# A change to a kernel

A Trainium2 kernel in raw Bass. Each change is traced through the code before it is run; then its result is given, and at the end why.

## The inputs

From the reference program:

~~~python
kernel_name = 'mk_hybrid_d1_jaxref_r4_e774d6'
~~~

The reference program's inputs, by name, type and shape:

~~~text
L0_attn_a_x: float32 [8, 2048, 256]
L0_attn_a_in_proj_w: float32 [512, 256]
L0_attn_a_sel_proj_w: float32 [2072, 256]
L0_attn_a_out_proj_w: float32 [256, 512]
L0_attn_a_A_log: float32 [8]
L0_attn_a_dt_bias: float32 [8]
L0_attn_a_rms_weight: float32 [512]
L0_attn_b_in_w: float32 [256, 768]
L0_attn_b_in_b: float32 [768]
L0_attn_b_short_w: float32 [768, 3]
L0_attn_b_short_b: float32 [768]
L0_attn_b_mlp_w1: float32 [3, 64]
L0_attn_b_mlp_b1: float32 [64]
L0_attn_b_mlp_w2: float32 [64, 64]
L0_attn_b_mlp_b2: float32 [64]
L0_attn_b_mlp_w3: float32 [64, 64]
L0_attn_b_mlp_b3: float32 [64]
L0_attn_b_mlp_wo: float32 [64, 256]
L0_attn_b_freq: float32 [1, 64]
L0_attn_b_filt_bias: float32 [256]
L0_attn_b_out_w: float32 [256, 256]
L0_attn_b_out_b: float32 [256]
L0_ffn_W_r: float32 [256, 256]
L0_ffn_W_k: float32 [256, 256]
L0_ffn_W_v: float32 [256, 256]
L0_ffn_mu_r: float32 [256]
L0_ffn_mu_k: float32 [256]
~~~

## The kernel

This version passes the check below. Parts that the changes do not touch are left out, as marked.

~~~python
import numpy as np
import concourse.bass as bass
from concourse import mybir
from collections import namedtuple
from contextlib import ExitStack
F32 = mybir.dt.float32
F32R = mybir.dt.float32r
ALU = mybir.AluOpType
ACT = mybir.ActivationFunctionType
BATCH, SEQ, DIM = 8, 2048, 256
HEADS, HEAD_U, STATE = 8, 64, 128
TOK = 128
CHUNKS = SEQ // TOK
TILES = BATCH * CHUNKS
COLS = TILES * HEADS
KT = DIM // 128
GROUP = 4
# ... lines 18 to 25 stand in the diff
TWO_PI_LO = float(2.0 * np.pi - 6.28125)
SIN_LIMIT = 3.1415925
def wait(eng, sem, value):
    if isinstance(value, int) and value <= 0:
        return
    eng.wait_ge(sem, value)
def over(ap, n):
    return ap.unsqueeze(len(ap.shape)).broadcast_to(list(ap.shape) + [n])
def normalise_tokens(nc, ctx, t):
    sb = lambda name, shape, dt=F32: ctx.enter_context(nc.sbuf_tensor(name, shape, dt))
    ps = lambda name, shape, dt=F32: ctx.enter_context(nc.psum_tensor(name, shape, dt))
    sem = lambda name: ctx.enter_context(nc.semaphore(name))
    w_scal = sb("w_scal", [128, KT, 32])
    R, GROUPS, LAGS, PEELED = 4, TILES // 4, 4, 2
    xg = [sb(f"xg{u}", [128, 4, DIM]) for u in range(R)]
    two = lambda name, shape: [sb(f"{name}{p}", shape) for p in range(2)]
# ... lines 42 to 66 left out
    with nc.Block() as block:
        @block.sync
        def _(sp):
            sp.wait_ge(consts, 1)
            sp.dma_start(w_scal[:, :, 0:24], t["w_scal"].rearrange("(k p) n -> p k n", p=128)).then_inc(w_in, 16)
# ... lines 72 to 99 left out
            g_.tensor_tensor(t["bound"][:, :], t["upto"][:, :], t["ident"][:, :], ALU.subtract)
            pool.drain()
            g_.tensor_scalar(t["bound"][:, :], t["bound"][:, :], BEYOND, None, ALU.mult)
            pool.drain()
            g_.tensor_tensor(t["bound"][:, :], t["bound"][:, :], t["ident"][:, :], ALU.add)
# ... lines 105 to 141 left out
        def _(pe):
# ... lines 143 to 162 left out
            def scalars_over(n, g, v):
# ... lines 164 to 166 left out
                nc.tensor.transpose(p_sc[p][:, :, :].rearrange("p q n -> p (q n)"), scT[p][:, :], t["ident"][:, :]).then_inc(scal_ready, 1)
# ... lines 168 to 173 left out
        def _(act):
# ... lines 175 to 185 left out
            def take_rows(n, g, v):
# ... lines 187 to 189 left out
                nc.scalar.copy(scT[p][:, :], p_scT[p][:, :]).then_inc(rows_taken, 1)
# ... lines 191 to 194 left out
            for p in range(2):
                act.wait_ge(xt_out[p], 16 * GROUPS // 2)
def scan_and_filter(nc, ctx, t):
    sb = lambda name, shape, dt=F32: ctx.enter_context(nc.sbuf_tensor(name, shape, dt))
    sem = lambda name: ctx.enter_context(nc.semaphore(name))
    HALF = SEQ // 2
    params = sb("params_all", [128, TILES, P_ALL])
# ... lines 202 to 208 stand in the diff
    params_flat = params[:, :, :].rearrange("p t n -> p (t n)")
    pos = params_flat[0:3, 0:SEQ]
    w1, w2, w3, wo = sb("mlp_w1", [3, FILT]), sb("mlp_w2", [128, FILT]), sb("mlp_w3", [128, FILT]), sb("mlp_wo", [128, DIM])
    freq_b = sb("freq_b", [128, 4])
    h, r, m = sb("mlp_h", [128, HALF]), sb("mlp_r", [128, HALF]), sb("mlp_m", [128, HALF])
    taps = sb("taps", [128, KT, TOK - 1 + SEQ])
# ... lines 215 to 217 left out
    pp = [ctx.enter_context(nc.psum_tensor(f"p_sp{k}", [128, COLS], F32)) for k in range(3)]
    ph = ctx.enter_context(nc.psum_tensor("p_mlp", [128, HALF], F32))
    names = "small_in weights_in weights_hi weights_done scan_dve scan_act scan_pe layer_out reduced sine taps_out stored".split()
    DT, LOGS, OMD, ANGLES, TURNED, PARAMS = range(1, 7)
    SOFT, EL, EXPS, SINES = range(1, 5)
    CUMULATED, SUMS, ROWS = range(1, 4)
    s = {n: sem("sf_" + n) for n in names}
    as3 = lambda ap: ap.rearrange("p (t h) -> p t h", h=HEADS)
    col = lambda at: params[:, :, at:at + HEADS]
    w_u, w_bc, in_w = t["w_u_sb"], t["w_bc_sb"], t["in_w_sb"]
    LAYERS = ((w1, pos), (w2, h), (w3, h))
    outs = ((ph, 0, 0), (pp[0], 0, 1), (pp[1], 1, 0), (pp[2], 1, 1))
    with nc.Block() as block:
        @block.sync
        def _(sp):
            by_k = lambda name: t[name].rearrange("(k p) n -> p k n", p=128)
            sp.dma_start(dt_bias[:, :], t["dt_bias"].partition_broadcast(128)).then_inc(s["small_in"], 16)
            sp.dma_start(a_neg[:, :], t["A_log"].partition_broadcast(128)).then_inc(s["small_in"], 16)
            sp.dma_start(pos, t["pos"]).then_inc(s["small_in"], 16)
            sp.dma_start(w1[:, :], t["mlp_w1"]).then_inc(s["small_in"], 16)
            for half in range(2):
                rows = slice(half * FILT, (half + 1) * FILT)
                for dst, src in ((w2, "mlp_w2"), (w3, "mlp_w3"), (wo, "mlp_wo"), (freq_b, "freq_b")):
                    sp.dma_start(dst[rows, :], t[src]).then_inc(s["small_in"], 16)
            for dst, src in ((raw_bc, by_k("w_bc")), (raw_u, by_k("w_u")), (raw_in, by_k("in_w")),
# ... lines 243 to 245 left out
                sp.dma_start(dst, src).then_inc(s["weights_in"], 16)
            sp.wait_ge(s["weights_done"], 1)
            for k in range(KT):
                sp.dma_start(taps[:, k, TOK - 1:], t["decay"][k * 128:(k + 1) * 128, :]).then_inc(s["weights_in"], 16)
# ... lines 250 to 259 stand in the diff
            w_out, rms_w, mu, mu_rest = t["w_out_sb"], t["rms_w_sb"], t["mu_sb"], t["mu_rest_sb"]
# ... lines 261 to 267 stand in the diff
            for k in range(4):
                g_.tensor_scalar(w_out[:, k, :], w_out[:, k, :], rms_w[:, k:k + 1], None, ALU.mult)
# ... lines 270 to 277 left out
            for n, (raw, (hi, lo)) in enumerate(((raw_bc, w_bc), (raw_u, w_u), (raw_in, in_w))):
                pool.wait_ge(s["weights_hi"], n + 1)
                for k in range(KT):
# ... lines 281 to 286 stand in the diff
            v_ = nc.vector
            scal = t["scal"]
# ... lines 289 to 309 left out
            v_.scalar_tensor_tensor(out=arr["m"][:, :], in0=arr["dt"][:, :], scalar=-1.0, in1=arr["dt"][:, :],
                                    op0=ALU.mult, op1=ALU.max).then_inc(s["scan_dve"], 1)
            reduce_layer(0)
            dve.wait_ge(s["scan_act"], SOFT)
# ... lines 314 to 318 left out
            v_.reciprocal(arr["m2"][:, :], arr["e2"][:, :])
            v_.tensor_tensor(as3(arr["dth"][:, :]), as3(arr["dt"][:, :]), scal[:, :, 16:24], ALU.mult)
            v_.tensor_tensor(as3(arr["a"][:, :]), as3(arr["dt"][:, :]),
                             a_neg[:, :].unsqueeze(1).broadcast_to([128, TILES, HEADS]), ALU.mult)
# ... lines 323 to 329 stand in the diff
            reduce_layer(1)
            dve.wait_ge(s["scan_pe"], CUMULATED)
            off4 = off.rearrange("p (b c h) -> p b c h", b=BATCH, c=CHUNKS)
# ... lines 333 to 341 left out
            dve.drain().then_inc(s["scan_dve"], 1)
            for shift, dst in ((0.0, turn), (0.25, arr["m"][:, :])):
# ... lines 344 to 354 left out
                if shift:
                    v_.tensor_scalar(dst, dst, 2.0 * np.pi * shift, None, ALU.add)
                    dve.drain()
                v_.tensor_scalar(dst, dst, SIN_LIMIT, -SIN_LIMIT, ALU.min, ALU.max)
# ... lines 359 to 366 stand in the diff
            v_.reciprocal(arr["e1"][:, :], arr["e2"][:, :])
            dve.drain()
            v_.scalar_tensor_tensor(out=col(P_RHO), in0=as3(arr["gam"][:, :]), scalar=TINY, in1=as3(arr["e1"][:, :]), op0=ALU.max, op1=ALU.mult)
            dve.wait_ge(s["scan_act"], SINES)
            pair = params[:, :, P_SIN:P_SIN + 16].rearrange("p t (h s) -> p t h s", s=2)
            v_.tensor_copy(col(P_COS), as3(arr["dt"][:, :]))
# ... lines 373 to 378 stand in the diff
            dve.drain().then_inc(s["scan_dve"], 1)
            reduce_layer(2)
# ... lines 381 to 387 left out
        def _(act):
            s_ = nc.scalar
            act.wait_ge(s["scan_dve"], DT)
# ... lines 391 to 396 left out
            act.drain().then_inc(s["scan_act"], 1)
            act.wait_ge(s["reduced"], 1)
            s_.activation(h[:, :], r[:, :], ACT.Sin).then_inc(s["sine"], 1)
            act.wait_ge(s["weights_in"], 16 * 11)
            for raw, (hi, lo) in ((raw_bc, w_bc), (raw_u, w_u), (raw_in, in_w)):
                s_.copy(hi[:, :, :], raw).then_inc(s["weights_hi"], 1)
            act.wait_ge(s["reduced"], 2)
# ... lines 404 to 416 stand in the diff
            s_.activation(arr["dt"][:, :], arr["m"][:, :], ACT.Sin)
            act.drain().then_inc(s["scan_act"], 1)
            act.wait_ge(s["reduced"], 3)
            s_.activation(h[:, :], r[:, :], ACT.Sin).then_inc(s["sine"], 1)
        @block.tensor
        def _(pe):
            mm = nc.tensor.matmul
            def filter_layer(layer):
                w, src = LAYERS[layer]
# ... lines 426 to 438 left out
            pe.wait_ge(s["scan_dve"], LOGS)
# ... lines 440 to 443 left out
            pe.wait_ge(s["scan_dve"], OMD)
# ... lines 445 to 450 left out
            pe.wait_ge(s["scan_dve"], ANGLES)
            for q in range(2):
                c = slice(q * 512, (q + 1) * 512)
                mm(pp[0][:, c], t["upto"][:, :], arr["a"][:, c], start=True, stop=True)
                mm(pp[1][:, c], t["after"][:, :], arr["a"][:, c], start=True, stop=True)
# ... lines 456 to 463 stand in the diff
            for bank, k, half in outs:
                rows = slice(half * FILT, (half + 1) * FILT)
                for q in range(2):
                    c = slice(q * 512, (q + 1) * 512)
                    last = mm(bank[:, c], wo[rows, k * 128:(k + 1) * 128], h[rows, c], start=True, stop=True)
                last.then_inc(s["layer_out"], 1)
def mixer_and_first_ffn(nc, ctx, t):
# ... lines 471 to 481 stand in the diff
    two = lambda name, shape, dt=F32: [sb(f"{name}{p}", shape, dt) for p in range(2)]
    xnT_raw = two("xnT_raw", [128, KT, TOK])
    xnT = [two(f"xnT{p}", [128, KT, TOK], F32R) for p in range(2)]
    par = two("par", [128, QUAD, P_ALL])
# ... lines 486 to 492 stand in the diff
    y_sq, half_sum, y_sum, ms_eps, y_rstd = sb("y_sq", [128, 512]), sb("half_sum", [128, 256]), sb("y_sum", [128, 128]), sb("ms_eps", [128, 1]), sb("y_rstd", [128, 1])
    x = two("x_quad", [128, QUAD, DIM])
    xn = {n: sb(f"xn_{n}", [128, QUAD, DIM]) for n in (1, 2)}
# ... lines 496 to 499 left out
    k_sq, gate = sb("k_sq", [128, KT, SPAN]), sb("gate", [128, QUAD, DIM])
    x2T = two("x2T", [128, KT, SPAN], F32R)
    conv, vx = sb("conv", [128, 6, SPAN]), sb("vx", [128, KT, SPAN])
    up_last, up_kept, up_before, halo, halo_more = (sb(n, [128, 6, 2]) for n in ("up_last", "up_kept", "up_before", "halo", "halo_more"))
# ... lines 504 to 515 stand in the diff
                               "residual2", "rstd2", "norm2", "x2n_over", "x2_hi", "x2_lo", "load_xnT0", "load_xnT1", "load_el0", "load_el1"), 2)
    PER_QUAD |= dict.fromkeys(BY_GROUP, 2 * QUAD)
    PER_QUAD |= dict.fromkeys(("widen", "took", "taps"), 6)
    def wait_for(eng, step, i):
        if step[:-1] in BY_GROUP:
            step, i = step[:-1], 2 * i + int(step[-1])
        each = 16 if step.startswith(("load", "store")) else 1
        wait(eng, s[step], min(i + 1, PER_QUAD.get(step, QUAD) * QUADS) * each if isinstance(i, int) else (i + 1) * each)
    def wait_loaded(eng, what, w):
        wait(eng, s[f"{what}{w.p}"], 16 * ((w.n - w.p) // 2 + 1) if isinstance(w.n, int) else 8 * (w.n + (2 - w.p)))
# ... lines 526 to 536 left out
    def bank_read(eng, uses, key, n):
        at = [name for name, _, _, _ in uses].index(key)
        if isinstance(n, int):
            for m, (_, reader, each, off) in enumerate(uses):
                wait_for(eng, reader, each * (n - (0 if m < at else 1)) + off)
        else:
            _, reader, each, off = uses[at - 1]
            wait_for(eng, reader, each * n + (off - (0 if at else each)))
    BC = "bc"
    heads = lambda ap: ap.rearrange("p (h n) -> p h n", h=GROUP)
# ... lines 547 to 549 left out
    of_group = lambda at, w, g: par[w.p][:, w.q, at + g * GROUP:at + (g + 1) * GROUP]
# ... lines 551 to 554 left out
            def tile(q, lag, step, *args):
                i = QUAD * n + q - lag
                if 0 <= i < TILES:
                    step(i, Place(i // QUAD, i % QUAD, i // QUAD % 2), *args)
            def quad(lag, step, *args):
                if 0 <= n - lag < QUADS:
                    step(n - lag, (n - lag) % 2, *args)
            body(tile, quad, n)
    with nc.Block() as block:
        @block.sync
        def _(sp):
            at = lambda n: n if isinstance(n, int) else sp.snap(n)
# ... lines 567 to 578 left out
            def load_el(i, w):
                rows_at, freed = at(i * (HEADS * TOK)), at(2 * i - 2)
                wait(sp, s["take_y"], freed)
                src = el_rows[bass.ds(rows_at, HEADS * TOK)]
# ... lines 583 to 585 left out
            def load_par(n, pp):
                par_at, freed = at(n * (QUAD * P_ALL)), at(n * QUAD - QUAD)
                taken = at(n * (2 * QUAD) - 2 * QUAD)
                wait(sp, s["carry_state"], freed)
# ... lines 590 to 595 stand in the diff
                wait(sp, s["store_x2"], stored)
                sp.dma_start(x[pp][:, :, :], rows("x", block_at)).then_inc(s[f"load_x{pp}"], 16)
# ... lines 598 to 601 left out
            def store_conv(n, pp):
                tok_at, done = at(n * SPAN), at(n * 1)
                wait_for(sp, "short_filter", done)
                sp.dma_start(flat["x0T_dram"][:, :, bass.ds(tok_at, SPAN)], conv[:, 0:KT, :]).then_inc(s["store_x0"], 16)
# ... lines 606 to 618 stand in the diff
                        quad(2, store_conv)
            rounds(body)
# ... lines 621 to 623 left out
        def _(pe):
            mm, tp = nc.tensor.matmul, nc.tensor.transpose
            pe.wait_ge(s["setup"], 1)
            def project_bc(i, w, g, c):
                wait_for(pe, "split_rest", i)
                wait_for(pe, f"rotate_{BC[c]}{1 - g}", i - 1 + g)
                for n, (p, q, k) in enumerate(SPLIT):
                    last = mm(p_bc[c][:, :], xnT[w.q % 2][p][:, k, :], w_bc[q][:, k, c * 1024 + g * W4:c * 1024 + (g + 1) * W4],
# ... lines 632 to 641 stand in the diff
                for n, (p, q, k) in enumerate(SPLIT):
                    last = mm(p_gram[:, :], xnT[w.q % 2][p][:, k, :], w_u[q][:, k, :], start=(n == 0), stop=(n == len(SPLIT) - 1))
# ... lines 644 to 650 left out
            def gram(i, w, g):
                wait_for(pe, f"copy_b{g}", i)
                wait_for(pe, f"copy_c{g}", i)
# ... lines 654 to 657 left out
                last.then_inc(s["gram"], 1)
            def outputs(i, w, g):
                wait_for(pe, f"mix{g}", i)
# ... lines 661 to 673 left out
                last.then_inc(s["outputs"], 1)
# ... lines 675 to 689 left out
            def sum_over(j, w, n, q):
                wait_for(pe, "pair_sums", j)
                bank_read(pe, BANK_POST[Y_BANK[q]], f"sum_over{q}", n)
                mm(p_post[Y_BANK[q]][:, 0:1], y_sum[:, :], t["ones"][:, 0:1], start=True, stop=True).then_inc(s["sum_over"], 1)
# ... lines 694 to 727 left out
            def x2n_over(n, pp):
# ... lines 729 to 734 left out
            def widen(n, pp, e):
# ... lines 736 to 792 left out
        def _(act):
            s_ = nc.scalar
            def split_xnT(i, w):
# ... lines 796 to 798 left out
                s_.copy(xnT[w.q % 2][0][:, :, :], xnT_raw[w.q % 2][:, :, :]).then_inc(s["split_hi"], 1)
            def exponentials(i, w, g):
                wait_for(act, f"logs{g}", i)
                wait_for(act, f"mix{g}", i - 1)
                s_.activation(decay[g][:, :], p_arg[:, :], ACT.Exp).then_inc(s["exp"], 1)
            def own_bounds(i, w, g):
                wait_loaded(act, "load_par", w)
                wait_for(act, f"own{g}", i - 1)
# ... lines 807 to 809 left out
                last.then_inc(s["diagonal"], 1)
            def copy_turned(i, w, g, c):
                wait_for(act, f"over_{BC[c]}{g}", i)
                wait_for(act, f"gram{g}", i - 1)
                if c == 1:
                    wait_for(act, f"outputs{g}", i - 1)
                s_.copy(turned_t[g][c][:, :], p_tr[:, :]).then_inc(s[f"copy_{BC[c]}"], 1)
            def copy_state(i, w):
                wait_for(act, "turn_state", i)
                wait_for(act, "outputs1", i - 1)
                s_.copy(state[1 - w.q % 2][:, :], p_tr[:, :]).then_inc(s["copy_state"], 1)
            def square_y(j, w):
                wait_for(act, "take_y1", j)
                wait_for(act, "pair_sums", j - 1)
                s_.activation(y_sq[:, :], yT[w.q % 2][:, :], ACT.Square, scale=float((HEADS * HEAD_U) ** -0.5)).then_inc(s["square_y"], 1)
            def mean_square(j, w, q):
                wait_for(act, "sum_over", j)
                wait_for(act, "scan_rstd", j - 1)
                s_.activation(ms_eps[:, :], p_post[Y_BANK[q]][:, 0:1], ACT.Identity, bias=rms_eps[:, :]).then_inc(s["mean_sq"], 1)
            def normalised(n, pp, which, half):
                wait_for(act, f"rstd{which}", 2 * n + half)
                wait_for(act, "xn_over" if which == 1 else "x2n_over", 2 * (n - 1) + 1)
                for q in (2 * half, 2 * half + 1):
                    last = s_.activation(xn[which][:, q, :], x[pp][:, q, :], ACT.Identity, scale=rstd[which][:, q:q + 1], bias=shift[which][:, q:q + 1])
                last.then_inc(s[f"norm{which}"], 1)
# ... lines 835 to 843 left out
            def relu_squared(n, pp, e):
                wait_for(act, "key", 2 * n + e)
                wait_for(act, "value", 2 * (n - 1) + 1)
                s_.activation(k_sq[:, e, :], p_post[e][:, :], ACT.Relu).then_inc(s["relu"], 1)
                act.drain()
                s_.activation(k_sq[:, e, :], k_sq[:, e, :], ACT.Square).then_inc(s["key_sq"], 1)
            def tanh(n, pp, h):
                wait_for(act, "receptance", 2 * n + h)
                wait_for(act, "residual2", 2 * (n - 1) + h)
                s_.activation(gate[:, 2 * h:2 * h + 2, :], p_post[1 - h][:, :].rearrange("p (q c) -> p q c", q=2), ACT.Tanh, scale=0.5).then_inc(s["tanh"], 1)
            def x2_hi(n, pp, k):
                wait_for(act, "x2n_over", 2 * n + k)
                wait_for(act, "widen", 6 * (n - 1) + 5)
                s_.copy(x2T[0][:, k, :], p_post[k][:, :]).then_inc(s["x2_hi"], 1)
            def take_up(n, pp, e):
                wait_for(act, "widen", 6 * n + e)
                wait_for(act, "halo", n)
                wait_for(act, "short_filter", n - 1)
                if e < KT:
                    wait_for(act, "store_x0", n - 1)
                column = p_post[W_BANK[e]]
# ... lines 865 to 870 stand in the diff
                    tile(q, 1, exponentials, 1)
                    if q == 1:
                        quad(2, x2_hi, 0)
# ... lines 874 to 914 left out
        def _(pool):
            g_ = nc.gpsimd
            for p in range(2):
                g_.memset(state[p][:, :], 0.0)
                g_.memset(state_p[p][:, :], 0.0)
# ... lines 920 to 937 stand in the diff
                if c == 0:
                    wait_for(pool, "new_state", i - 2)
                g_.tensor_tensor(turned(w, g, c)[:, :], rot1[c][:, :], rot2[c][:, :], ALU.add).then_inc(s[f"turn_{BC[c]}"], 1)
            def decay_values(i, w):
                wait_for(pool, "gate_values", i)
                wait_for(pool, "new_state", i - 1)
                g_.tensor_tensor(all_heads(u_w[:, :]), all_heads(u_g[:, :]), over(param(P_W, w), HEAD_U), ALU.mult).then_inc(s["weigh_values"], 1)
# ... lines 945 to 959 left out
            def layer_rstd(n, pp, which, half):
                wait_for(pool, f"residual{which}", 4 * n + 2 * half + 1 if which == 1 else 2 * n + half)
                wait_for(pool, f"norm{which}", 2 * (n - 1) + half)
# ... lines 963 to 966 left out
                g_.tensor_tensor(shift[which][:, c], minus_mean[which][:, c], rstd[which][:, c], ALU.mult).then_inc(s[f"rstd{which}"], 1)
# ... lines 968 to 975 left out
            def before_filter(n, pp):
                wait_for(pool, "took", 6 * (n - 1) + 5)
                wait_for(pool, "short_filter", n - 1)
# ... lines 979 to 986 left out
                g_.tensor_tensor(halo[:, :, 0], halo[:, :, 0], halo_more[:, :, 0], ALU.add).then_inc(s["halo"], 1)
            split_xnT(0, Place(0, 0, 0))
            def body(tile, quad, n):
# ... lines 990 to 1002 stand in the diff
                    tile(q, 0, add_turned, 1, 0)
                    if q == 0:
# ... lines 1005 to 1013 left out
        def _(dve):
            v_ = nc.vector
            def rotate(i, w, g, c):
# ... lines 1017 to 1019 left out
                wait_loaded(dve, "load_par", w)
# ... lines 1021 to 1023 left out
                v_.tensor_tensor(parts(rot2[c][:, :]), parts(p_bc[c][:, :])[:, :, ::-1, :],
                                 over(sin.rearrange("p (h s) -> p h s", s=2), STATE // 2), ALU.mult).then_inc(s[f"rotate_{BC[c]}"], 1)
            def gate_values(i, w):
# ... lines 1027 to 1029 left out
                v_.tensor_tensor(all_heads(u_g[:, :]), all_heads(p_gram[:, :]), over(param(P_G, w), HEAD_U), ALU.mult).then_inc(s["gate_values"], 1)
            def cut_decay(i, w, g):
                wait_for(dve, f"diagonal{g}", i)
                wait_for(dve, f"exp{g}", i)
                v_.tensor_tensor(decay[g][:, :], decay[g][:, :], own[g][:, :], ALU.min).then_inc(s["own"], 1)
            def weigh_gram(i, w, g):
                wait_for(dve, f"gram{g}", i)
                wait_for(dve, f"own{g}", i)
                wait_for(dve, f"outputs{g}", i - 1)
                v_.tensor_tensor(mix[g][:, :], p_gram[:, :], decay[g][:, :], ALU.mult).then_inc(s["mix"], 1)
            def take_y(i, w, g):
                wait_for(dve, f"outputs{g}", i)
# ... lines 1042 to 1047 left out
                v_.tensor_tensor(yT[w.q % 2][:, g * H64:(g + 1) * H64], p_y[:, 0:H64], y_from[g][:, :], ALU.add).then_inc(s["take_y"], 1)
# ... lines 1049 to 1052 left out
            def moments(which, places, src, by):
# ... lines 1054 to 1060 left out
                v_.tensor_scalar(var_eps[which][:, c], mean_var[which][:, c, 1], LN_EPS, None, ALU.add).then_inc(s[by], 1)
# ... lines 1062 to 1091 left out
            def x2_lo(n, pp, k):
                wait_for(dve, "x2_hi", 2 * n + k)
                v_.tensor_tensor(x2T[1][:, k, :], p_post[k][:, :], x2T[0][:, k, :].bitcast(F32), ALU.subtract).then_inc(s["x2_lo"], 1)
            def taps(n, pp, e):
# ... lines 1096 to 1102 left out
            def short_filter(n, pp):
# ... lines 1104 to 1109 left out
                v_.tensor_tensor(by_tile(vx[:, :, :])[:, :, ::-1], by_tile(conv[:, 4:6, :]), by_tile(conv[:, 2:4, :]), ALU.mult).then_inc(s["short_filter"], 1)
# ... lines 1111 to 1154 left out
def long_convolution(nc, ctx, t):
    sb = lambda name, shape, dt=F32: ctx.enter_context(nc.sbuf_tensor(name, shape, dt))
    sem = lambda name: ctx.enter_context(nc.semaphore(name))
    U, Q, SLOTS = 4, 4, 8
    H, LAGS64 = TOK // 2, 2 * CHUNKS
    PAIRS, QUADS = DIM // 2, DIM // U
    ident = t["ident"]
# ... lines 1162 to 1186 left out
    ROW = TOK - 1 + SEQ
    taps = t["taps_dram"].rearrange("d n -> (d n)")
    with nc.Block() as block:
        @block.sync
        def _(sp):
            flat = {n: t[n].rearrange("c t n -> (c t n)") for n in ("vxT_dram", "x0T_dram", "yT_dram")}
            QUAD = U * TILES * TOK
            rows = lambda name, m: flat[name][m * QUAD:(m + 1) * QUAD].rearrange("(u t n) -> t u n", u=U, t=TILES)
            def fill(n):
                slot = n % SLOTS
                wait(sp, conv_ready, n - SLOTS + 1)
                for c in range(2):
                    src = taps[(2 * n + c) * ROW + H:(2 * n + c + 1) * ROW]
# ... lines 1200 to 1257 left out
        def _(pe):
            mm, tp = nc.tensor.matmul, nc.tensor.transpose
# ... lines 1260 to 1334 left out
def project_and_second_ffn(nc, ctx, t):
    sb = lambda name, shape, dt=F32: ctx.enter_context(nc.sbuf_tensor(name, shape, dt))
    two = lambda name, shape: [sb(f"{name}_{p}", shape) for p in range(2)]
# ... lines 1338 to 1340 left out
    R, SLOTS = 8, 4
    load_in = [ctx.enter_context(nc.semaphore(f"load{u}")) for u in range(SLOTS)]
    stored = [ctx.enter_context(nc.semaphore(f"stored{u}")) for u in range(SLOTS)]
    ident = t["ident"]
# ... lines 1345 to 1352 left out
    x_r, x_k, tanh_r, k_sq = two("x_r3", [128, KT, TOK]), two("x_k3", [128, KT, TOK]), two("tanh3", [128, DIM]), two("k_sq3", [128, KT, TOK])
# ... lines 1354 to 1357 left out
    def wait_for(eng, step, i):
        wait(eng, s[step], i + 1)
    def in_slot(sem, each, g, v, back=0):
        return sem[v % SLOTS], each * (R // SLOTS * g + (v - back) // SLOTS + 1)
    LAGS = 6
# ... lines 1363 to 1375 left out
    with nc.Block() as block:
        @block.sync
        def _(sp):
            at = lambda n: n if isinstance(n, int) else sp.snap(n)
# ... lines 1380 to 1442 left out
        def _(act):
            s_ = nc.scalar
# ... lines 1445 to 1456 left out
            def r_and_k(g, v):
# ... lines 1458 to 1464 left out
                s_.activation(tanh_r[p][:, :], p_rk[p][:, 0:DIM], ACT.Tanh, scale=0.5).then_inc(s["r_and_k2"], 1)
# ... lines 1466 to 1471 left out
        def _(pe):
            mm, tp = nc.tensor.matmul, nc.tensor.transpose
# ... lines 1474 to 1513 left out
        def _(dve):
# ... lines 1515 to 1537 left out
            def output(g, v):
# ... lines 1539 to 1543 left out
                wait(dve, *in_slot(stored, 16, g, v, SLOTS))
                v_.scalar_tensor_tensor(out=out[v % SLOTS][:, :], in0=gated[p][:, :], scalar=0.5, in1=x3[v % R][:, :], op0=ALU.mult, op1=ALU.add).then_inc(s["output2"], 1)
            def body(on):
                on(0, add_and_stats)
                on(2, shift_mix)
                on(4, output)
# ... lines 1550 to 1562 stand in the diff
            t[n] = nc.dram_tensor(n, (DIM, TILES, TOK), F32, kind="Internal").ap()
        keepers = lambda name, shape: ctx.enter_context(nc.sbuf_tensor(name, shape, F32))
        for n in ("w_r", "w_k", "w_v"):
            t[n + "_sb"] = keepers(n + "_sb", [128, KT, DIM])
        t["mu_sb"] = keepers("mu_sb", [128, 2, KT])
        with ExitStack() as mixer:
# ... lines 1569 to 1580 stand in the diff
                    scan_and_filter(nc, c, t)
            with ExitStack() as c:
                mixer_and_first_ffn(nc, c, t)
        with ExitStack() as c:
# ... lines 1585 to 1591 stand in the diff
    import concourse.bacc as _bacc
    from concourse import mybir as _mybir
    from concourse.bass_utils import run_bass_kernel_spmd as _run
# ... lines 1595 to 1597 left out
    order = (_np.arange(2 * HEADS)[:, None] * STATE
             + _np.concatenate([_np.arange(0, STATE, 2), _np.arange(1, STATE, 2)])[None]).reshape(-1)
    where = _np.linspace(0.0, 1.0, SEQ, dtype=f32)
    turn = (2.0 * _np.pi * _np.linspace(0.0, SEQ - 1.0, SEQ) / SEQ).astype(f32) * f32(1e-4)
# ... lines 1602 to 1614 stand in the diff
        "w_r": a["ffn_W_r"].T, "w_k": a["ffn_W_k"].T, "w_v": a["ffn_W_v"].T,
        "mu": _np.stack([a["ffn_mu_r"].reshape(KT, 128).T, a["ffn_mu_k"].reshape(KT, 128).T], axis=1),
        "in_w": a["b_in_w"], "in_b": a["b_in_b"].reshape(-1, 128).T,
# ... lines 1618 to 1626 left out
~~~

## The check

Each version is built for the chip and then run in the instruction-level simulator with its race detector on. The run must end, and the outputs must be finite and agree with the reference within bounds. A version can fail by a data race, a semaphore race, a deadlock, NaN or inf, wrong values, a read of memory that it has not written, or a refusal by the build. The simulator fills memory that was never written with NaN and refuses most reads of bytes that still belong to an earlier tile.

## Change 1, to the kernel above

~~~diff
--- before.py
+++ after.py
@@ -18,8 +18,8 @@
 INNER = 3 * DIM
 FILT = 64
 LN_EPS, RMS_EPS = 1e-5, 1e-6
-P_COS, P_SIN, P_A, P_G, P_RHO, P_W, P_EL, P_ET, P_ALL = 0, 8, 24, 40, 48, 56, 64, 72, 76
-P_EARLY = P_G
+P_COS, P_SIN, P_G, P_RHO, P_W, P_EL, P_ET, P_ALL = 0, 8, 24, 32, 40, 48, 56, 60
+PIECES, GRID = 4, 98304.0
 BEYOND, TINY = 1e38, 1e-30
 ROUND = 12582912.0
 TWO_PI_HI = 6.28125
@@ -202,7 +202,8 @@
     arr = {n: sb("sp_" + n, [128, COLS]) for n in ("e1", "e2", "dt", "dth", "gam", "a", "m", "m2")}
     scal_flat = t["scal"][:, :, :].rearrange("p t n -> p (t n)")
     off, ang, turn = (scal_flat[:, k * COLS:(k + 1) * COLS] for k in range(3))
-    a_hi = sb("sp_a_hi", [128, COLS], F32R)
+    cum = [sb(f"sp_cum{p}", [128, COLS]) for p in range(PIECES)]
+    coarse, fine = cum[0], cum[2]
     omd = sb("sp_omd", [128, COLS + HEADS])
     dt_bias, a_neg = sb("dt_bias", [128, HEADS]), sb("a_neg", [128, HEADS])
     el_rows = arr["dth"][:, :].rearrange("p (b n) -> p b n", b=BATCH)
@@ -250,10 +251,12 @@
             sp.wait_ge(s["scan_dve"], PARAMS)
             sp.dma_start(t["params_dram"], params[:, :, :]).then_inc(s["stored"], 16)
             sp.dma_start(t["el_dram"].rearrange("(b p) n -> p b n", p=128), el_rows).then_inc(s["stored"], 16)
+            for p in range(PIECES):
+                sp.dma_start(t["cum_dram"][p].rearrange("(b c) n -> c b n", c=128), cum[p][:, :].rearrange("c (b n) -> c b n", b=BATCH)).then_inc(s["stored"], 16)
             for k in range(KT):
                 sp.wait_ge(s["taps_out"], 2 * k + 2)
                 sp.dma_start(t["taps_dram"][k * 128:(k + 1) * 128, :], taps[:, k, :]).then_inc(s["stored"], 16)
-            sp.wait_ge(s["stored"], 64)
+            sp.wait_ge(s["stored"], 16 * (4 + PIECES))
         @block.gpsimd
         def _(pool):
             g_ = nc.gpsimd
@@ -261,7 +264,6 @@
             short, in_b, all_taps_b, keep = t["short_sb"], t["in_b_sb"], t["all_taps_b_sb"], t["keep_sb"]
             g_.memset(keep[:, :], 1.0)
             g_.memset(t["rms_eps_sb"][:, :], RMS_EPS)
-            g_.tensor_copy(t["after_r"][:, :], t["after"][:, :])
             pool.drain()
             g_.memset(keep[:, :].rearrange("p (b c) -> p b c", b=BATCH)[:, :, 0], 0.0)
             pool.wait_ge(s["weights_in"], 16 * 11)
@@ -281,6 +283,13 @@
                     g_.tensor_tensor(lo[:, k, :], raw[:, k, :], hi[:, k, :].bitcast(F32), ALU.subtract)
             pool.drain()
             g_.memset(taps[:, :, 0:TOK - 1], 0.0)
+            pool.drain().then_inc(s["weights_done"], 1)
+            pool.wait_ge(s["scan_dve"], LOGS)
+            g_.tensor_scalar(coarse[:, :], arr["a"][:, :], GRID, None, ALU.add)
+            pool.drain()
+            g_.tensor_scalar(coarse[:, :], coarse[:, :], GRID, None, ALU.subtract)
+            pool.drain()
+            g_.tensor_tensor(fine[:, :], arr["a"][:, :], coarse[:, :], ALU.subtract)
             pool.drain().then_inc(s["weights_done"], 1)
         @block.vector
         def _(dve):
@@ -323,7 +332,6 @@
             dve.drain().then_inc(s["scan_dve"], 1)
             v_.tensor_tensor(arr["gam"][:, :], arr["m2"][:, :], arr["dt"][:, :], ALU.mult)
             v_.tensor_scalar(arr["m2"][:, :], arr["m2"][:, :], -1.0, 1.0, ALU.mult, ALU.add)
-            v_.tensor_copy(a_hi[:, :], arr["a"][:, :])
             dve.drain()
             v_.tensor_tensor(omd[:, 0:COLS], arr["m2"][:, :], arr["dt"][:, :], ALU.mult)
             dve.drain().then_inc(s["scan_dve"], 1)
@@ -359,8 +367,6 @@
                 dve.drain()
             dve.drain().then_inc(s["scan_dve"], 1)
             dve.wait_ge(s["weights_done"], 1)
-            v_.tensor_copy(col(P_A), as3(a_hi[:, :].bitcast(F32)))
-            v_.tensor_tensor(col(P_A + HEADS), as3(arr["a"][:, :]), as3(a_hi[:, :].bitcast(F32)), ALU.subtract)
             v_.tensor_scalar(arr["e2"][:, :], arr["e1"][:, :], 1e-30, None, ALU.max)
             v_.tensor_copy(col(P_G), as3(arr["e1"][:, :]))
             dve.drain()
@@ -373,6 +379,8 @@
             v_.tensor_copy(pair[:, :, :, 1], as3(off))
             v_.tensor_scalar(pair[:, :, :, 0], as3(off), -1.0, None, ALU.mult)
             dve.wait_ge(s["scan_act"], EXPS)
+            for k in range(2):
+                v_.tensor_tensor(cum[2 * k + 1][:, :].bitcast(F32R), pp[1 + k][:, :], cum[2 * k][:, :], ALU.subtract)
             by_seq = params[:, :, :].rearrange("p (b c) n -> p b c n", b=BATCH)
             v_.memset(by_seq[:, :, 0, P_EL:P_ALL], 0.0)
             v_.memset(el_rows[0:HEADS, :, :], 0.0)
@@ -404,13 +412,16 @@
             s_.activation(h[:, :], r[:, :], ACT.Sin).then_inc(s["sine"], 1)
             act.wait_ge(s["scan_pe"], SUMS)
             act.wait_ge(s["weights_done"], 1)
-            s_.activation(col(P_EL), as3(pp[0][:, :]), ACT.Exp).then_inc(s["scan_act"], 1)
+            s_.activation(col(P_EL), as3(pp[0][:, :]), ACT.Exp)
             s_.activation(col(P_W), as3(pp[1][:, :]), ACT.Exp)
             for e in range(2):
                 rows = slice(e * HEAD_U, (e + 1) * HEAD_U)
                 s_.activation(params[rows, :, P_ET:P_ET + HEADS // 2], as3(pp[2][rows, :])[:, :, e::2], ACT.Exp)
+            act.drain().then_inc(s["scan_act"], 1)
             act.wait_ge(s["scan_pe"], ROWS)
             s_.activation(el_rows, pp[0][:, :].rearrange("p (b n) -> p b n", b=BATCH), ACT.Exp)
+            for k in range(2):
+                s_.copy(cum[2 * k][:, :].bitcast(F32R), pp[1 + k][:, :])
             act.drain().then_inc(s["scan_act"], 1)
             act.wait_ge(s["scan_dve"], TURNED)
             s_.activation(off, turn, ACT.Sin)
@@ -456,8 +467,10 @@
                 last = mm(pp[2][:, c], t["ones"][:, :], arr["a"][:, c], start=True, stop=True)
             last.then_inc(s["scan_pe"], 1)
             pe.wait_ge(s["scan_act"], EL)
-            for b in range(BATCH):
-                last = mm(pp[0][:, b * TOK:(b + 1) * TOK], arr["a"][:, b * 128:(b + 1) * 128], t["upto"][:, :], start=True, stop=True)
+            pe.wait_ge(s["weights_done"], 2)
+            for dst, src in ((pp[0], arr["a"]), (pp[1], coarse), (pp[2], fine)):
+                for b in range(BATCH):
+                    last = mm(dst[:, b * TOK:(b + 1) * TOK], src[:, b * 128:(b + 1) * 128], t["upto"][:, :], start=True, stop=True)
             last.then_inc(s["scan_pe"], 1)
             pe.wait_ge(s["scan_act"], EXPS)
             pe.wait_ge(s["sine"], 3)
@@ -471,11 +484,12 @@
     sb = lambda name, shape, dt=F32: ctx.enter_context(nc.sbuf_tensor(name, shape, dt))
     W4 = GROUP * STATE
     H64 = GROUP * HEAD_U
+    GROUPS = HEADS // GROUP
     QUAD = 4
     QUADS = TILES // QUAD
     SPAN = QUAD * TOK
-    ident, upto, after, bound = t["ident"], t["upto"], t["after"], t["bound"]
-    w_u, w_bc, in_w, after_r = t["w_u_sb"], t["w_bc_sb"], t["in_w_sb"], t["after_r"]
+    ident, bound = t["ident"], t["bound"]
+    w_u, w_bc, in_w = t["w_u_sb"], t["w_bc_sb"], t["in_w_sb"]
     w_out, in_b, short, all_taps_b = t["w_out_sb"], t["in_b_sb"], t["short_sb"], t["all_taps_b_sb"]
     w_r, w_k, w_v, mu, mu_rest = t["w_r_sb"], t["w_k_sb"], t["w_v_sb"], t["mu_sb"], t["mu_rest_sb"]
     keep, rms_eps = t["keep_sb"], t["rms_eps_sb"]
@@ -486,7 +500,8 @@
     rot1, rot2 = two("rot1_", [128, W4]), two("rot2_", [128, W4])
     turned_b, turned_c = [two(f"turned_b{g}", [128, W4]) for g in range(2)], two("turned_c", [128, W4])
     turned_t = [two(f"turned_t{g}", [128, W4]) for g in range(2)]
-    steps = two("steps", [128, W4], F32R)
+    sums_t, sums_s = two("sums_t", [128, GROUPS, W4], F32R), sb("sums_s", [128, 2 * QUAD, TOK], F32R)
+    ROWS = PIECES * HEADS
     decay, own, mix = two("decay", [128, W4]), two("own", [128, W4]), two("mix", [128, W4])
     u_g, u_w, state, state_p = sb("u_g", [128, 512]), sb("u_w", [128, 512]), two("state", [128, 512]), two("state_p", [128, 512])
     y_from, yT, el = two("y_from", [128, H64]), two("yT", [128, 512]), two("el", [128, 4, TOK])
@@ -504,12 +519,12 @@
     bank = [ctx.enter_context(nc.psum_tensor(f"bank{k}", [128, 512], F32)) for k in range(8)]
     p_bc, p_tr, p_arg, p_gram, p_y, p_post = bank[0:2], bank[2], bank[3], bank[4], bank[5], bank[6:8]
     p_state = p_arg
-    names = ("project_b project_c rotate_b rotate_c turn_b turn_c over_b over_c copy_b copy_c steps logs exp diagonal own gram mix outputs take_y "
+    names = ("project_b project_c rotate_b rotate_c turn_b turn_c over_b over_c copy_b copy_c logs exp diagonal own gram mix outputs take_y "
              "values gate_values weigh_values new_state fade carry_state turn_state copy_state split_hi split_rest sum_over mean_sq square_y pair_sums scan_rstd project_out "
              "residual1 rstd1 norm1 xn_over first_column shifted mixed key relu key_sq receptance tanh value gated residual2 rstd2 norm2 "
-             "x2n_over x2_hi x2_lo widen took taps halo short_filter setup load_xnT0 load_xnT1 load_par0 load_par1 load_x0 load_x1 load_el0 load_el1 "
+             "x2n_over x2_hi x2_lo widen took taps halo short_filter setup load_xnT0 load_xnT1 load_par0 load_par1 load_x0 load_x1 load_el0 load_el1 load_sums0 load_sums1 load_pick picked "
              "store_x2 store_x0 store_vx").split()
-    BY_GROUP = set(names[:19])
+    BY_GROUP = set(names[:18])
     s = {n: ctx.enter_context(nc.semaphore(n)) for n in names}
     PER_QUAD = dict.fromkeys(("store_x2", "store_x0", "store_vx", "first_column", "halo", "short_filter"), 1)
     PER_QUAD |= dict.fromkeys(("rstd1", "norm1", "xn_over", "shifted", "mixed", "key", "relu", "key_sq", "receptance", "tanh", "value", "gated",
@@ -590,6 +605,16 @@
                 wait(sp, s["take_y"], taken)
                 sp.dma_start(par[pp][:, :, :], flat["params_dram"][:, bass.ds(par_at, QUAD * P_ALL)]
                              .rearrange("p (q n) -> p q n", q=QUAD)).then_inc(s[f"load_par{pp}"], 16)
+            def load_sums(n, pp):
+                wait(sp, s["setup"], 1)
+                wait_for(sp, "logs1", QUAD * (n - 1) - 1)
+                for p in range(PIECES):
+                    tiles = t["cum_dram"][p, n * SPAN // TOK * HEADS:(n + 1) * SPAN // TOK * HEADS, :]
+                    at = ROWS + p * QUAD
+                    sp.dma_start(sums_t[pp][at:at + QUAD, :, :].bitcast(F32), tiles.rearrange("(q g h) n -> q g (h n)", q=QUAD, g=GROUPS))\
+                        .then_inc(s[f"load_sums{pp}"], 16)
+                    sp.dma_start(sums_s[p * HEADS:(p + 1) * HEADS, pp * QUAD:(pp + 1) * QUAD, :].bitcast(F32), tiles.rearrange("(q h) n -> h q n", q=QUAD))\
+                        .then_inc(s[f"load_sums{pp}"], 16)
             def load_x(n, pp):
                 block_at, read, stored = at(n * BLOCK), at(2 * n - 2), at(16 * n - 16)
                 wait(sp, s["norm2"], read)
@@ -606,13 +631,16 @@
                 sp.dma_start(flat["vxT_dram"][:, :, bass.ds(tok_at, SPAN)], vx[:, :, :]).then_inc(s["store_vx"], 16)
             for i in range(2):
                 load_xnT(i, Place(0, i, 0))
+            sp.dma_start(gate[0:2 * ROWS, :, :], t["pick"].rearrange("r (q n) -> r q n", q=QUAD)).then_inc(s["load_pick"], 16)
             load_par(0, 0)
+            load_sums(0, 0)
             def body(tile, quad, n):
                 for q in range(QUAD):
                     tile(q, -2, load_xnT)
                     tile(q, 0, load_el)
                     if q == 1:
                         quad(-1, load_par)
+                        quad(-1, load_sums)
                         quad(2, store_x2)
                         quad(0, load_x)
                     if q == 3:
@@ -632,10 +660,10 @@
                               start=(n == 0), stop=(n == len(SPLIT) - 1))
                 last.then_inc(s[f"project_{BC[c]}"], 1)
             def decay_logs(i, w, g):
-                wait_for(pe, f"steps{g}", i)
+                wait(pe, s["picked"], 1)
+                wait(pe, s[f"load_sums{w.p}"], 16 * 2 * PIECES * (w.n // 2 + 1))
                 bank_read(pe, BANK_ARG, f"logs{g}", i)
-                mm(p_arg[:, :], after_r[:, :], steps[0][:, :], start=True, stop=False)
-                mm(p_arg[:, :], after_r[:, :], steps[1][:, :], start=False, stop=True).then_inc(s["logs"], 1)
+                mm(p_arg[:, :], sums_s[:, w.p * QUAD + w.q, :], sums_t[w.p][:, g, :], start=True, stop=True).then_inc(s["logs"], 1)
             def project_u(i, w):
                 wait_for(pe, "split_rest", i)
                 bank_read(pe, BANK_GRAM, "values", i)
@@ -865,6 +893,11 @@
                 s_.activation(up_last[:, e, :], column[:, SPAN - 2:SPAN], ACT.Identity, bias=in_b[:, e:e + 1])
                 s_.activation(conv[:, e, :], column[:, :], ACT.Identity, scale=short[:, e, 2:3], bias=all_taps_b[:, e:e + 1]).then_inc(s["took"], 1)
             split_xnT(0, Place(0, 0, 0))
+            act.wait_ge(s["load_pick"], 16)
+            for p in range(2):
+                s_.copy(sums_t[p][0:ROWS, :, :], gate[0:ROWS, :, :].rearrange("r q n -> r (q n)").rearrange("r (g n) -> r g n", g=GROUPS))
+            s_.copy(sums_s[ROWS:2 * ROWS, :, :], gate[ROWS:2 * ROWS, :, :].rearrange("r q n -> r (q n)").rearrange("r (m n) -> r m n", n=TOK))
+            act.drain().then_inc(s["picked"], 1)
             def body(tile, quad, n):
                 for q in range(QUAD):
                     tile(q, -1, split_xnT)
@@ -920,18 +953,18 @@
             g_.memset(x_last[:, :], 0.0)
             g_.memset(minus_one[:, :], -1.0)
             g_.memset(up_last[:, :, :], 0.0)
+            pool.drain()
+            for p in range(2):
+                g_.memset(sums_t[p][ROWS:2 * ROWS, :, :].bitcast(F32), 0.0)
+            pool.drain()
+            for p in range(2):
+                g_.memset(sums_t[p][2 * ROWS:, :, :].bitcast(F32), 0.0)
+            g_.memset(sums_s[2 * ROWS:, :, :].bitcast(F32), 0.0)
             pool.drain().then_inc(s["setup"], 1)
             def split_xnT(i, w):
                 wait_for(pool, "split_hi", i)
                 g_.tensor_tensor(xnT[w.q % 2][1][:, :, :], xnT_raw[w.q % 2][:, :, :], xnT[w.q % 2][0][:, :, :].bitcast(F32),
                                  ALU.subtract).then_inc(s["split_rest"], 1)
-            def masked_steps(i, w, g):
-                wait_loaded(pool, "load_par", w)
-                wait_for(pool, f"logs{1 - g}", i - 1 + g)
-                for p in range(2):
-                    last = g_.tensor_tensor(heads(steps[p][:, :]), upto[:, :].unsqueeze(1).broadcast_to([128, GROUP, TOK]),
-                                            over(of_group(P_A + p * HEADS, w, g), TOK), ALU.mult)
-                last.then_inc(s["steps"], 1)
             def add_turned(i, w, g, c):
                 wait_for(pool, f"rotate_{BC[c]}{g}", i)
                 wait_for(pool, f"over_{BC[c]}{g}", i - 1)
@@ -990,13 +1023,11 @@
                 for q in range(QUAD):
                     tile(q, -1, split_xnT)
                     tile(q, 2, pair_sums)
-                    tile(q, 0, masked_steps, 0)
                     tile(q, 0, add_turned, 0, 1)
                     tile(q, 1, decay_values)
                     tile(q, 0, add_turned, 0, 0)
                     tile(q, 1, fade_state)
                     tile(q, 2, scan_rstd)
-                    tile(q, 0, masked_steps, 1)
                     tile(q, 0, add_turned, 1, 1)
                     if q == 0:
                         quad(2, layer_rstd, 2, 0)
@@ -1550,13 +1581,13 @@
             rounds(dve, body)
 def build(nc, t):
     with ExitStack() as ctx:
-        const = lambda name, dt=F32: ctx.enter_context(nc.sbuf_tensor(name, [128, 128], dt))
-        for n in ("ident", "upto", "after", "ones", "nxt", "wrap", "bound"):
-            t[n] = const(n)
+        for n in ("ident", "ones", "bound"):
+            t[n] = ctx.enter_context(nc.sbuf_tensor(n, [128, 128], F32))
         t["minus_half"] = ctx.enter_context(nc.sbuf_tensor("minus_half", [128, 4], F32))
         t["xnT_dram"] = nc.dram_tensor("xnT_dram", (TILES, 128, KT, TOK), F32, kind="Internal").ap()
         t["params_dram"] = nc.dram_tensor("params_dram", (128, TILES, P_ALL), F32, kind="Internal").ap()
         t["el_dram"] = nc.dram_tensor("el_dram", (COLS, TOK), F32, kind="Internal").ap()
+        t["cum_dram"] = nc.dram_tensor("cum_dram", (PIECES, COLS, TOK), F32, kind="Internal").ap()
         t["taps_dram"] = nc.dram_tensor("taps_dram", (DIM, TOK - 1 + SEQ), F32, kind="Internal").ap()
         t["x2_dram"] = nc.dram_tensor("x2_dram", (TILES * TOK, DIM), F32, kind="Internal").ap()
         for n in ("x0T_dram", "vxT_dram", "yT_dram"):
@@ -1569,12 +1600,13 @@
             weight = lambda name, shape, dt=F32: mixer.enter_context(nc.sbuf_tensor(name, shape, dt))
             for n, width in (("w_u", 512), ("w_bc", 2048), ("in_w", INNER)):
                 t[n + "_sb"] = [weight(f"{n}{p}", [128, KT, width], F32R) for p in range(2)]
-            t["after_r"] = weight("after_r", [128, 128], F32R)
             for n, shape in (("w_out", [128, 4, DIM]), ("rms_w", [128, 4]), ("in_b", [128, 6]), ("short", [128, 6, 4]), ("all_taps_b", [128, 6]),
                              ("mu_rest", [128, 2, KT]), ("keep", [128, TILES // 4]), ("rms_eps", [128, 1])):
                 t[n + "_sb"] = weight(n, shape)
             with ExitStack() as early:
                 t["scal"] = early.enter_context(nc.sbuf_tensor("scal", [128, TILES, 24], F32))
+                for n in ("upto", "after", "nxt", "wrap"):
+                    t[n] = early.enter_context(nc.sbuf_tensor(n, [128, 128], F32))
                 with ExitStack() as c:
                     normalise_tokens(nc, c, t)
                 with ExitStack() as c:
@@ -1585,7 +1617,7 @@
             long_convolution(nc, c, t)
         with ExitStack() as c:
             project_and_second_ffn(nc, c, t)
-_OWN = ("x", "w_scal", "dt_bias", "A_log", "pos", "mlp_w1", "mlp_w2", "mlp_w3", "mlp_wo", "freq_b", "decay",
+_OWN = ("x", "pick", "w_scal", "dt_bias", "A_log", "pos", "mlp_w1", "mlp_w2", "mlp_w3", "mlp_wo", "freq_b", "decay",
         "w_u", "w_bc", "w_out", "rms_w", "w_r", "w_k", "w_v", "mu", "in_w", "in_b", "short", "filt_bias", "out_w", "out_b")
 def kernel(**inputs):
     import numpy as _np
@@ -1602,13 +1634,17 @@
     pos = _np.stack([where, _np.cos(turn), -_np.sin(turn)]).astype(f32)
     deltas = _np.linspace(_np.log(0.01) / 1.5, _np.log(0.01) / 0.3, DIM).astype(f32)
     decay = _np.exp(-where[None, :] * _np.abs(deltas)[:, None]).astype(f32)
+    pick = _np.zeros((2 * PIECES * HEADS, HEADS), f32)
+    pick[:PIECES * HEADS] = -_np.tile(_np.eye(HEADS), (PIECES, 1))
+    pick[PIECES * HEADS:PIECES * HEADS + PIECES * 4] = _np.tile(_np.eye(4), (PIECES, 2))
+    pick = pick.repeat(TOK, axis=1)
     arrays = {
         "x": a["a_x"].reshape(TILES * TOK, DIM),
         "w_scal": a["a_sel_proj_w"][2 * HEADS * STATE:].T,
         "dt_bias": a["a_dt_bias"], "A_log": a["a_A_log"],
         "pos": pos, "mlp_w1": a["b_mlp_w1"], "mlp_w2": a["b_mlp_w2"], "mlp_w3": a["b_mlp_w3"], "mlp_wo": a["b_mlp_wo"],
         "freq_b": _np.stack([a["b_freq"][0], a["b_mlp_b1"], a["b_mlp_b2"], a["b_mlp_b3"]], axis=1),
-        "decay": decay,
+        "decay": decay, "pick": pick,
         "w_u": a["a_in_proj_w"].T,
         "w_bc": a["a_sel_proj_w"][order].T,
         "w_out": a["a_out_proj_w"].T, "rms_w": a["a_rms_weight"].reshape(-1, 128).T,
~~~

### Trace

1. The hunks in order.
   - The parameter layout shrinks from 76 to 60 columns (P_A is gone); PIECES=4 and GRID=98304 arrive.
   - Scan buffers: `a_hi` out, `cum[0..3]` in, with `coarse`=cum[0] and `fine`=cum[2].
   - SP stores four `cum_dram` pieces; `stored` target 128.
   - Pool drops `after_r`, then makes coarse and fine after LOGS; `weights_done` reaches 2.
   - DVE drops P_A and adds cum[1], cum[3] from pp[1], pp[2].
   - ACT moves the EL increment behind a drain and copies cum[0], cum[2].
   - PE makes three row products.
   - Mixer: `steps` out, `sums_t`, `sums_s` in; names, BY_GROUP, `load_sums`, `pick` through `gate`, `decay_logs`, ACT copies, Pool memsets, `masked_steps` removed.
   - Constants move to `early`; host `pick` is added.

2. Layout. P_SIN 8..23, P_G 24..31, P_RHO 32, P_W 40, P_EL 48, P_ET 56..59. No overlap, and HEADS//2=4 fits P_ET. `params` has 128*60=7680 elements; `pos` takes 2048. The raw weights (4096, 1024, 1536) are placed in omitted lines. The `weights_done` waits before params and taps are overwritten suggest both hold them. With bc in taps (4350 elements), params needs 2048+1024+1536=4608; with bc and in_w in params it needs exactly 7680. The printed lines show no overrun.

3. Pool's new block: does `a` exist at LOGS? scan_dve 1 comes from the `m` operation, and 2 from the drain after `arr["a"]` is written. Yes. Each dependent Pool operation has a drain between. Can it deadlock? LOGS needs SOFT from ACT and reduce_layer(0); neither needs weights_done 2. PE alone waits for 2, late. No cycle.

4. PSUM reuse in the scan. PE overwrites pp[0..2] after EL=2. ACT raises EL only after all three exponential groups and a drain, so moving the increment covers pp[1] and pp[2]. ACT then waits ROWS, by which time PE has finished reading coarse and fine, and overwrites cum[0], cum[2]. EXPS=3 follows a drain. DVE waits EXPS and reads pp[1], pp[2] and cum[0], cum[2].

5. Could PE's final `outs` matmuls overwrite pp[1] while DVE subtracts? EXPS alone would not prevent it. PE also waits `sine` 3, which ACT raises after `reduced` 3, from `reduce_layer(2)`, issued after DVE's drain for PARAMS. The reads are finished first. The four cum stores also wait PARAMS. Stores: params, el, 4 cum, 2 taps = 8 DMAs, 128, matching 16*(4+4).

6. Numbers in the scan. 98304 lies in [65536,131072), so adding it rounds `a` to 1/128; coarse sums are exact and fine holds the rest. Each sum is split into an F32R-rounded part and an F32R remainder. Row c, column b*128+n goes to DRAM row b*128+c = tile*8+head. Consistent with `load_sums`.

7. `decay_logs` by hand. sums_s rows 0..31 hold cum_p[h',q,s]; sums_t rows 0..31 hold -1 where h'=h, giving -cum[s]. sums_s rows 32+4p+q' hold 1 where q'=q (pick tiles eye(4) twice for m=0..7); sums_t holds cum_p[q',g,h,t], giving +cum[t]. Result: cum[t]-cum[s], as before for t>=s. Pick rows 48..63 are zeros, sums_t rows 48..127 are memset, sums_s rows 64..127 memset. Every row has a writer.

8. For t<s the argument was 0 and is now positive, since `a` is negative; exp may overflow to inf. Does it reach an output? `bound` is (upto-ident)*1e38+ident, so below the diagonal it is 0, and cut_decay takes min(exp, own), giving 0 even for inf. Not NaN. An intermediate inf remains possible if a checker objects; A_log is not printed.

9. Partition starts: memsets at 32 length 32, 64 length 64; ACT copies at 0 and 32 length 32. The DMA rows start at 32+4p in sums_t and at 8p in sums_s, legal for a DMA. dst [4,2,512] matches src (q g h) n; dst [8,4,128] matches h q n. Pool memset of row 32..63 and the DMA into 32..47: `load_sums` waits `setup`. ACT's rows are disjoint from both. `gate` is loaded 64x1024, matching pick's 8*128 columns; ACT waits load_pick 16 and later tanh overwrites `gate` on the same engine after a drain.

10. Trips. load_sums(0): logs1 at -5 gives a value below 1, skipped. load_sums(2): tile 3, logs>=8, all of quad 0, the last user of slot 0. load_sums(31): tile 119, logs>=240, all of quad 29. PE waits 128*(n//2+1): 128, 128, 256, up to 2048. A second set on one semaphore starts only after the former was consumed, so the Trainium skill's warning (DMA: Bandwidth & Descriptors) about two in-flight DMAs filling one count does not bite, because PE waits for all eight.

11. `load_sums` slices with plain `n` and no bass.ds. Could n be a register? The printed end of the round helper passes `i = QUAD * n + q - lag` through `if 0 <= i < TILES`, an integer test, so n is a Python integer there.

12. BY_GROUP: removing `steps` leaves project_b..take_y as 18 names; `names[:18]` is exact. Removed `masked_steps` carried wait_loaded(load_par) on Pool. Pool still reads par in decay_values, which waits gate_values, after DVE's rotate waited for par. The removed logs wait protected only `steps`.

13. Space. Scan: about 115.6 KB local plus 79.7 KB outer, 195 KB against about 208 KiB. Mixer: growth 8192+4096-4096-512-512-2048=5120 bytes; printed buffers come to about 202,244, with lines 496 to 499 omitted. The total cannot be formed; about 10.6 KB remains for them.

14. F32R: cum is written through F32R outputs, so its bits are already rounded; DMAs use F32 on both sides, so no cast is asked of SP. `upto`, `after`, `nxt`, `wrap` are filled and used while `early` is open; printed mixer code no longer names them.

15. Weighing. No certain fault appears. The riskiest new access is DVE reading pp[1], pp[2] before the filter outputs land, closed by `sine` 3 behind `reduced` 3. Residual risks are mixer space and the overflowing exponent. A pass is forecast.

Verdict before the run: it passes the check (chance of passing: 73 in 100).

### Result

The version produced NaN or inf.

~~~text
NonfiniteError: dt.float32@bank3_set:[[512, 128], [1, 512]]_acted has 11337 nonfinite elements, 17.29888916015625%
~~~

## Trying a fix

Step 8 found this: bank3 is `p_arg`, and 11337 of its 65536 exponentials (17.3%) are nonfinite, consistent with overflow where t<s, before `cut_decay`. The new `decay_logs` product sets it off. The argument needs a ceiling of zero before `ACT.Exp`; ACT can supply it without another semaphore.

~~~diff
--- before.py
+++ after.py
@@ -829,5 +829,7 @@
                 wait_for(act, f"logs{g}", i)
                 wait_for(act, f"mix{g}", i - 1)
-                s_.activation(decay[g][:, :], p_arg[:, :], ACT.Exp).then_inc(s["exp"], 1)
+                s_.activation(decay[g][:, :], p_arg[:, :], ACT.Relu, scale=-1.0)
+                act.drain()
+                s_.activation(decay[g][:, :], decay[g][:, :], ACT.Exp, scale=-1.0).then_inc(s["exp"], 1)
             def own_bounds(i, w, g):
                 wait_loaded(act, "load_par", w)
~~~

Relu of the negated argument leaves causal entries at their size and turns t<s entries into 0, so the second activation yields 1 there and `cut_decay` still removes it. The drain orders the in-place pair, and `exp` still rises once, after both, so no count or space changes. The remaining risk is a race or a precision fault in the new sums that the early stop hid; the traced waits make a pass likely. Chance of passing: 84 in 100.

The patched version passed the check.

The run confirms that bounding the argument at zero before `ACT.Exp` removes the nonfinite activation, and that the new sums pass the check; the patched version was not run on a chip. The patch cures the fault and keeps the whole change. It adds one activation and one drain on ACT for each tile and group. That `cut_decay` removes the ones rests on `own_bounds`, partly left out.

## Why change 1 failed

The deciding rule comes from the message: an activation result may not be nonfinite, even if a later step discards it.

Before the change, `mm(p_arg[:, :], after_r[:, :], steps[0][:, :], ...)` took its moving operand from `upto` times `a`. Row k counted only for k > s and k <= t, so every argument with t < s was exactly 0.

On a chip, `cut_decay` would likely take min(inf, 0) = 0, since `bound` is 0 there, so only the checker objects. That was not run, and part of `own_bounds` is left out.

The trace in hindsight. Step 8 holds. It derived "exp may overflow to inf", found that `cut_decay` gives 0 even then, and added that "An intermediate inf remains possible if a checker objects". It did not settle that point against the check. The check asks for finite outputs but also lists "NaN or inf" as a failure without limiting it to outputs, and `exponentials` writes `decay[g]` before `cut_decay` trims it.

The printed code showed that nothing bounded the argument: `masked_steps`, which multiplied by `upto`, is removed, and no clamp stands between `decay_logs` and `ACT.Exp`. A sum over up to 127 steps need only pass about 88.7. The input magnitudes are not printed, but that made the risk open, not small.

Step 7's "as before for t>=s" holds and leaves the other half to be judged. Step 15 went wrong: it named the DVE read of pp[1], pp[2] as the riskiest access, left the exponent as a residual and forecast a pass. The patched version passed with those reads and the mixer's space unchanged.

To carry over. When a masked sum is replaced by a difference of cumulative sums ahead of an exponential, bound the argument in the discarded triangle too, unless its size is known to stay below the overflow. A later min with 0 does not satisfy a checker that tests each activation result.
